# Attention with layer norm and a top-2 mixture-of-experts feed-forward layer

A Trainium2 kernel in raw Bass, and a series of changes to it. Each change is traced through the code, then its result is given.

The printed constants fit 32 batches of 256 tokens and 8 experts, which gives 64 blocks of sorted rows, 28 expert pairs, 156 items and 78 steps of two items. A first pipelined loop computes attention, normalisation and routing per batch, and stores the rows to DRAM. The Vector engine then sorts tokens by expert pair and fills `act_tab`, `pe_tab` and `ve_tab`, which name the expert and block of every item. In the second loop the Pool engine gathers blocks, the Scalar engine copies blocks and weights and applies Silu, the Tensor engine runs `up` and `down`, the Vector engine multiplies and accumulates into `rows_all`, and finished blocks are normalised and scattered out. Counted semaphores order the engines, and `steps` unrolls the ends of each loop around a `Fori` of four steps per trip.

## The inputs

The reference program's inputs, by name, type and shape:

~~~text
L0_attn_x: float32 [32, 256, 128]
L0_attn_W_qkv: float32 [384, 128]
L0_ffn_gate_w: float32 [8, 128]
L0_ffn_w1: float32 [8, 128, 256]
L0_ffn_w2: float32 [8, 256, 128]
L0_ffn_w3: float32 [8, 128, 256]
~~~

## The kernel

This version passes the check below. Parts that the changes do not touch are left out, as marked.

~~~python
from contextlib import ExitStack
import concourse.bass as bass
from concourse import mybir
F32 = mybir.dt.float32
BF16 = mybir.dt.bfloat16
I32 = mybir.dt.int32
U32 = mybir.dt.uint32
ALU = mybir.AluOpType
ACT = mybir.ActivationFunctionType
X = mybir.AxisListType.X
P = 128
EPS = 1e-5
class At:
    def __init__(self, quarter, offset):
        self.quarter, self.offset = quarter, offset
    def __add__(self, n):
        return At(self.quarter, self.offset + n)
    def __sub__(self, n):
        return At(self.quarter, self.offset - n)
    @property
    def number(self):
        return self.quarter * 4 + self.offset
    @property
    def slot(self):
        return self.offset % 4
    @property
    def half(self):
        return self.offset % 2
    @property
    def turn(self):
        return self.quarter + self.offset // 4
    def valid(self, count):
        return not isinstance(self.quarter, int) or 0 <= self.number < count
def wait(engine, semaphore, value):
    if not isinstance(value, int) or value > 0:
        engine.wait_ge(semaphore, value)
def steps(engine, first_whole, last_whole, last, step):
    turns = (last_whole + 1 - first_whole) // 4
    for n in range(first_whole):
        step(At(0, n))
    with engine.Fori(0, turns) as turn:
        for n in range(4):
            step(At(turn, first_whole + n))
    for n in range(first_whole + 4 * turns, last + 1):
        step(At(0, n))
def pair_path(experts):
    path, start = [], 1
    for a in range(experts - 1):
        rest = [b for b in range(a + 1, experts) if b != start]
        path += [(a, b) for b in [start] + rest]
        start = path[-1][1] if path[-1][1] > a + 1 else experts - 1
    assert len(set(path)) == experts * (experts - 1) // 2
    assert all(set(p) & set(q) for p, q in zip(path, path[1:]))
    return path
def attention_moe(nc, x, w_qkv, gate_w, w1, w2, w3, out):
    BATCHES, N, D = x.shape
    E, _, H = w1.shape
    C = N // P
    TILES = BATCHES * C
    TOKENS = BATCHES * N
    K = 2
    HC = H // P
    PATH = pair_path(E)
    PAIRS = len(PATH)
    ROW = D + E + 1
    TAG = D + E
    BLOCKS = TOKENS // P
    ITEMS = (K * BLOCKS + PAIRS - 1 + 1) // 2 * 2
    DONE_LAG = PAIRS // 2 + 1
    GROUP = 8
    SCALE = float(D) ** -0.5
    WE = 2 * H
# ... lines 73 to 77 left out
    rows_dram = nc.dram_tensor("rows", [TOKENS, ROW], F32, kind="Internal").ap()
    row_tiles = rows_dram.rearrange("(b c p) r -> b p c r", p=P, c=C)
    with ExitStack() as ctx:
        def sb(name, shape, dt=F32):
            return ctx.enter_context(nc.sbuf_tensor(name, shape, dt))
        def sem(name):
            return ctx.enter_context(nc.semaphore(name))
        def sems(name, n):
            return [sem(f"{name}{i}") for i in range(n)]
# ... lines 87 to 101 left out
        slot_f = sb("slot_f", [P, BLOCKS])
        edge_i = sb("edge_i", [P, 1], I32)
        lane_i = sb("lane_i", [P, 1], I32)
        edge_f = sb("edge_f", [P, 2])
        eps_col = sb("eps_col", [P, C])
# ... lines 107 to 114 left out
        w13 = sb("w13", [P, E, 2, H])
        w2s = sb("w2s", [P, E, WE])
        xin = sb("xin", [P, 4, C, D])
        xT = sb("xT", [P, 2, N])
# ... lines 119 to 127 left out
        rstd = sb("rstd", [P, 2, C])
        x1 = sb("x1", [P, 4, C, ROW])
        x1T = sb("x1T", [P, 2, N])
        top = sb("top", [P, 2, C, 8])
# ... lines 132 to 150 left out
        pos_f = sb("pos_f", [P, TILES])
        pos_i = sb("pos_i", [P, TILES], I32)
        posrow_i = sb("posrow_i", [P, TILES], I32)
        posrow = sb("posrow", [P, TILES])
        posblk_i = sb("posblk_i", [P, TILES], I32)
        posblk = sb("posblk", [P, TILES])
        rowhot = sb("rowhot", [P, 2, GROUP, P], BF16)
        blkhot = sb("blkhot", [P, 2, GROUP, BLOCKS], BF16)
        blktok = sb("blktok", [P, 2, GROUP, 2, BLOCKS], BF16)
        tiles_bf = sb("tiles_bf", [P, TILES], BF16)
        lane_f = sb("lane_f", [P, 1])
        sorted_f = sb("sorted_f", [P, BLOCKS])
        below = sb("below", [BLOCKS, PAIRS])
        inside = sb("inside", [BLOCKS, PAIRS])
        among = sb("among", [BLOCKS, E, PAIRS])
        active = sb("active", [BLOCKS, E])
        scan = sb("scan", [BLOCKS, E], BF16)
        cells = sb("cells", [BLOCKS, E])
        past = sb("past", [BLOCKS, ITEMS, E])
        npast = sb("npast", [BLOCKS, ITEMS], BF16)
        cell_i = sb("cell_i", [1, ITEMS], I32)
        blk_i = sb("blk_i", [1, ITEMS], I32)
        exp_i = sb("exp_i", [1, ITEMS], I32)
        pe_tab = sb("pe_tab", [1, ITEMS + 2, 2], I32)
        ve_tab = sb("ve_tab", [1, ITEMS + 2, 2], I32)
        act_tab = sb("act_tab", [1, ITEMS], I32)
        rows_all = sb("rows_all", [P, BLOCKS + 1, ROW])
        xT_all = sb("xT_all", [P, BLOCKS + 1, P])
        row_in = sb("row_in", [P, 4, ROW])
        w_now = sb("w_now", [P, 2, WE])
        act1 = sb("act1", [P, 2, HC * P])
        gated = sb("gated", [P, 4, HC * P])
        stats2 = sb("stats2", [P, 2, 6])
        mv2 = sb("mv2", [P, 4, 2])
        rstd2 = sb("rstd2", [P, 4, 1])
        res = sb("res", [P, 4, D])
        token = sb("token", [P, 4, 1], U32)
        aim_at = sb("aim_at", [P, 4, 1], U32)
        rows_flat = rows_all[:].rearrange("p b r -> p (b r)")
        xT_flat = xT_all[:].rearrange("p b t -> p (b t)")
        w13_flat = w13[:].rearrange("p e j h -> p (e j h)")
        w2_flat = w2s[:].rearrange("p e c -> p (e c)")
        bank = [ctx.enter_context(nc.psum_tensor(f"bank{i}", [P, 512], F32)) for i in range(8)]
# ... lines 194 to 202 left out
        y_ps = [bank[2], bank[3], bank[4], bank[5]]
        blkT_ps = [bank[6], bank[7]]
        w_loaded = sem("w_loaded")
        e_loaded = sem("e_loaded")
# ... lines 207 to 251 left out
        count_ready = sem("count_ready")
        table = sem("table")
        rowhot_ready = sem("rowhot_ready")
        blkhot_ready = sem("blkhot_ready")
        tiles_put = sem("tiles_put")
        lanes_put = sem("lanes_put")
        group_done = sem("group_done")
        scan_ready = sem("scan_ready")
        blocks_before = sem("blocks_before")
        npast_ready = sem("npast_ready")
        cells_ready = sem("cells_ready")
        aimed = sem("aimed")
        items_known = sem("items_known")
        gathered = sems("gathered", 4)
        turned = sem("turned")
        blkT_kept = sem("blkT_kept")
        w_placed = sem("w_placed")
        h_ready = sem("h_ready")
        act_ready = sem("act_ready")
        gated_ready = sem("gated_ready")
        y_ready = sem("y_ready")
        summed = sem("summed")
        stats2_ready = sem("stats2_ready")
        mv2_ready = sem("mv2_ready")
        rstd2_ready = sem("rstd2_ready")
        res_ready = sem("res_ready")
        stored = sems("stored", 4)
        POOL_CONSTANTS = 12 + PAIRS
        WHOLE = (6, 29)
        LAST = BATCHES - 1 + 5
        STEPS = ITEMS // 2
        WHOLE2 = (DONE_LAG + 2, BLOCKS - 5)
        LAST2 = BLOCKS - 1 + DONE_LAG + 2
        def load_values(engine, registers, table, tops):
            engine.load(registers, table)
            return [nc.s_assert_within(engine.snap(r), 0, top, skip_runtime_bounds_check_because=
                                       "an item's expert is below E, its block at most BLOCKS")
                    for r, top in zip(registers, tops)]
        TOP_EXPERT = (E - 1) * WE
        TOP_BLOCK = BLOCKS * P
        TOP_COLUMN = BLOCKS * ROW
        block = ctx.enter_context(nc.Block())
        @block.sync
        def _(sp):
            sp.dma_start(w_in[:], w_qkv.rearrange("(j e) d -> e j d", e=P)).then_inc(w_loaded, 16)
            sp.dma_start(gate_in[:], gate_w).then_inc(w_loaded, 16)
            def load(b):
                wait(sp, hid_ready, (b - 3).number)
                sp.dma_start(xin[:, b.slot], x_tiles[b.number]).then_inc(x_loaded[b.slot], 16)
            def keep(b):
                sp.wait_ge(scored, (b + 1).number)
                sp.dma_start(row_tiles[b.number], x1[:, b.slot]).then_inc(rows_stored[b.slot], 16)
            def step(i):
                if (i + 2).valid(BATCHES):
                    load(i + 2)
                if (i - 5).valid(BATCHES):
                    keep(i - 5)
                if isinstance(i.quarter, int) and i.number == 2:
                    sp.dma_start(w13[:, :, 0, :], w1.rearrange("e d h -> d e h")).then_inc(e_loaded, 16)
                if isinstance(i.quarter, int) and i.number == 4:
                    sp.dma_start(w13[:, :, 1, :], w3.rearrange("e d h -> d e h")).then_inc(e_loaded, 16)
                if isinstance(i.quarter, int) and i.number == 5:
                    for c in range(HC):
                        sp.dma_start(w2s[:, :, c * D:(c + 1) * D],
# ... lines 316 to 320 left out
        def _(pool):
# ... lines 322 to 330 left out
            pool.iota(expert_i[:], [[1, E]], 0, 0).then_inc(made, 1)
            pool.iota(item_i[:], [[1, ITEMS]], 0, 0).then_inc(made, 1)
            pool.iota(slot_i[:], [[P, BLOCKS]], 0, 1).then_inc(made, 1)
            pool.iota(edge_i[:], [[0, 1]], 0, P).then_inc(made, 1)
# ... lines 335 to 339 left out
            def deviation(b):
                pool.wait_ge(mv_ready, (b + 1).number * C)
                pool.tensor_tensor(var[:, 0:C], mv[:, b.half, :, 1], eps_col[:, 0:C], ALU.add).then_inc(var_ready, 1)
                pool.wait_ge(var_ready, (b + 1).number)
                pool.tensor_tensor(rstd[:, b.half, :], var[:, 0:C], minus_half[:, 0:C], ALU.pow)\
                    .then_inc(rstd_ready, 1)
            def score_rows(b):
                pool.wait_ge(rtotal_ready, (b + 1).number)
                pool.tensor_tensor(chosen[:], onehot[:, b.slot, :, 0, :], onehot[:, b.slot, :, 1, :], ALU.add)\
                    .then_inc(chosen_ready, 1)
                pool.wait_ge(chosen_ready, (b + 1).number)
                pool.tensor_tensor(weight[:], chosen[:], expd[:, b.slot], ALU.mult).then_inc(weight_ready, 1)
                pool.wait_ge(weight_ready, (b + 1).number)
                pool.tensor_tensor(x1[:, b.slot, :, D:D + E], weight[:],
                                   rtotal[:, b.slot, :, None].broadcast_to([P, C, E]), ALU.mult)\
                    .then_inc(scored, 1)
            def see(b):
                pool.wait_ge(pairhot_ready, (b + 1).number)
                at = 2 * b.half
                pool.tensor_tensor(seen[:, at + 1], seen[:, at], pairhot[:, b.slot, 0], ALU.add)\
                    .then_inc(seen_ready, 1)
                pool.wait_ge(seen_ready, b.number * C + 1)
                pool.tensor_tensor(seen[:, (at + 2) % 4], seen[:, at + 1], pairhot[:, b.slot, 1], ALU.add)\
                    .then_inc(seen_ready, 1)
            def keep_pairs(b):
                pool.tensor_tensor(pairhot_all[:, bass.ds(b.number * C, C), :], pairhot[:, b.slot],
                                   pairhot[:, b.slot], ALU.mult).then_inc(pairs_kept, 1)
            def step(i):
                if (i - 2).valid(BATCHES):
                    deviation(i - 2)
                if (i - 4).valid(BATCHES):
                    see(i - 4)
                if (i - 5).valid(BATCHES):
                    score_rows(i - 5)
                    keep_pairs(i - 5)
# ... lines 375 to 377 left out
            for g in range(TILES // GROUP):
                pool.wait_ge(blkhot_ready, g + 1)
                pool.tensor_tensor(blktok[:, g % 2, :, 0, :], blkhot[:, g % 2],
                                   tiles_bf[:, g * GROUP:(g + 1) * GROUP, None].broadcast_to([P, GROUP, BLOCKS]),
                                   ALU.mult).then_inc(tiles_put, 1)
            for s in range(4):
                pool.wait_ge(rows_stored[s], BATCHES // 4 * 16)
            def gather(n):
                pool.wait_ge(aimed, (n + 1).number)
                pool.sem_inc(pool_turns)
                pool.indirect_dma_start(
                    out=row_in[:, n.slot, :], out_offset=None, in_=rows_dram,
                    in_offset=bass.IndirectOffsetOnAxis(ap=aim_at[:, n.slot, :], axis=0))\
                    .then_inc(gathered[n.slot], 16)
            def deviation2(f):
                pool.wait_ge(mv2_ready, (f + 1).number)
                pool.tensor_tensor(var[:, 0:1], mv2[:, f.slot, 1:2], eps_col[:, 0:1], ALU.add).then_inc(var2_ready, 1)
                pool.wait_ge(var2_ready, (f + 1).number)
                pool.tensor_tensor(rstd2[:, f.slot, :], var[:, 0:1], minus_half[:, 0:1], ALU.pow)\
                    .then_inc(rstd2_ready, 1)
            def scatter_out(f):
                pool.wait_ge(res_ready, (f + 1).number)
                pool.sem_inc(pool_turns)
                pool.indirect_dma_start(
                    out=out_rows, in_=res[:, f.slot, :], in_offset=None,
                    out_offset=bass.IndirectOffsetOnAxis(ap=token[:, f.slot, :], axis=0))\
                    .then_inc(stored[f.slot], 16)
            def step2(m):
                if (m + 4).valid(BLOCKS):
                    gather(m + 4)
                if (m - DONE_LAG - 2).valid(BLOCKS):
                    scatter_out(m - DONE_LAG - 2)
                if (m - DONE_LAG).valid(BLOCKS):
                    deviation2(m - DONE_LAG)
            for n in range(4):
                gather(At(0, n))
            steps(pool, *WHOLE2, LAST2, step2)
            for s in range(4):
                pool.wait_ge(stored[s], BLOCKS // 4 * 16)
        @block.scalar
        def _(act):
            act.preload_act_table(ACT.Exp)
            act.wait_ge(prep_ps, 1)
            act.activation(wqk[:], bank[0][:, 0:D], ACT.Copy, scale=SCALE).then_inc(prep_sb, 1)
            act.wait_ge(prep_ps, 2)
            act.activation(wvT[:], bank[1][:, 0:D], ACT.Copy).then_inc(prep_sb, 1)
            act.wait_ge(prep_ps, 3)
            act.activation(gateT[:], bank[2][:, 0:E], ACT.Copy).then_inc(prep_sb, 1)
            act.wait_ge(made_v, 3)
            def keep_xT(b):
                act.wait_ge(xT_ready, (b + 1).number)
                act.activation(xT[:, b.half], xT_ps, ACT.Copy).then_inc(xT_kept, 1)
            def keep_yv(b):
                act.wait_ge(yv_ready, (b + 1).number)
                act.activation(yv[:, b.half].rearrange("p j n -> p (j n)"), yv_ps, ACT.Copy)\
                    .then_inc(yv_kept, 1)
            def exponent(b):
                act.wait_ge(nmax_ready, (b + 1).number)
                for c in range(C):
                    act.activation(prob[:, b.half, c, :], s_ps[:, c, :], ACT.Exp,
                                   bias=nmax[:, b.half, c:c + 1],
                                   accum_out=psum_[:, b.half, c:c + 1]).then_inc(prob_ready, 1)
            def keep_pT(b):
                act.wait_ge(pT_ready, (b + 1).number)
                act.activation(probT[:, b.half], pT_ps, ACT.Copy).then_inc(pT_kept, 1)
            def keep_x1T(b):
                act.wait_ge(x1T_ready, (b + 1).number)
                act.activation(x1T[:, b.half], x1T_ps, ACT.Copy).then_inc(x1T_kept, 1)
                act.activation(x1[:, b.slot, :, TAG], slot_f[:, bass.ds(b.number * C, C)], ACT.Copy)
            def exponent_logits(b):
                act.wait_ge(shifted_ready, (b + 1).number)
                for c in range(C):
                    act.activation(expd[:, b.slot, c, :], shifted[:, b.half, c, :], ACT.Exp,
                                   accum_out=total[:, b.slot, c:c + 1]).then_inc(expd_ready, 1)
# ... lines 452 to 457 left out
                    keep_yv(i)
                if (i - 3).valid(BATCHES):
                    keep_x1T(i - 3)
                if (i - 1).valid(BATCHES):
                    keep_pT(i - 1)
                if (i + 1).valid(BATCHES):
                    keep_xT(i + 1)
            keep_xT(At(0, 0))
            steps(act, *WHOLE, LAST, step)
            act.preload_act_table(ACT.Silu)
            for g in range(TILES // GROUP):
                act.wait_ge(blkhot_ready, g + 1)
                act.activation(blktok[:, g % 2, :, 1, :], blkhot[:, g % 2], ACT.Copy, scale=lane_f[:, 0:1])\
                    .then_inc(lanes_put, 1)
            def keep_block(n):
                act.activation(xT_all[:, bass.ds(n.number, 1), :], blkT_ps[n.half][:, None, 0:P], ACT.Copy)\
                    .then_inc(blkT_kept, 1)
                act.activation(rows_all[:, bass.ds(n.number, 1), :], row_in[:, n.slot, None, :], ACT.Copy)
            def silu(m, k):
                act.wait_ge(h_ready, (m.number * 2) + (k + 1))
                act.activation(act1[:, k], h_ps[k][:, 0:HC * P], ACT.Silu).then_inc(act_ready, 1)
            def place_w(k, expert):
                act.activation(w_now[:, k], w13_flat[:, bass.ds(expert, WE)], ACT.Copy).then_inc(w_placed, 1)
            experts = [act.alloc_register(f"expert{k}") for k in range(2)]
            def step2(m):
                if (m + 1).valid(STEPS):
                    expert = load_values(act, experts, act_tab[0:1, bass.ds((m + 1).number * 2, 2)],
                                         [TOP_EXPERT] * 2)
                for k in range(2):
                    if m.valid(STEPS):
                        silu(m, k)
                    if (m + 1).valid(STEPS):
                        place_w(k, expert[k])
                if (m + 2).valid(BLOCKS):
                    keep_block(m + 2)
            for n in range(2):
                act.wait_ge(turned, n + 1)
                keep_block(At(0, n))
            act.wait_ge(e_loaded, 16 * (2 + HC))
            act.wait_ge(items_known, 1)
            expert = load_values(act, experts, act_tab[0:1, 0:2], [TOP_EXPERT] * 2)
            for k in range(2):
                place_w(k, expert[k])
            steps(act, *WHOLE2, LAST2, step2)
        @block.tensor
        def _(pe):
            pe.wait_ge(w_loaded, 32)
            pe.wait_ge(made, 2)
            pe.matmul(bank[0][:, 0:D], w_in[:, 0, :], w_in[:, 1, :], start=True, stop=True).then_inc(prep_ps, 1)
            pe.transpose(bank[1][:, 0:D], w_in[:, 2, :], ident[:]).then_inc(prep_ps, 1)
            pe.transpose(bank[2][:, 0:E], gate_in[:, :], ident[0:E, 0:E]).then_inc(prep_ps, 1)
            pe.wait_ge(prep_sb, 3)
            pe.wait_ge(made, 5)
            pe.wait_ge(made_v, 1)
            def turn_x(b):
                pe.wait_ge(x_loaded[b.slot], 16 * (b.turn + 1))
                for c in range(C):
                    ins = pe.transpose(xT_ps[:, c * P:(c + 1) * P], xin[:, b.slot, c, :], ident[:])
                ins.then_inc(xT_ready, 1)
            def project(b):
                pe.wait_ge(xT_kept, (b + 1).number)
                pe.matmul(yv_ps[:, 0:N], wqk[:], xT[:, b.half, :], start=True, stop=True)
                for c in range(C):
                    ins = pe.matmul(yv_ps[:, N + c * D:N + (c + 1) * D], xT[:, b.half, c * P:(c + 1) * P],
                                    wvT[:], start=True, stop=True)
                ins.then_inc(yv_ready, 1)
            def weigh(b):
                pe.wait_ge(pT_kept, (b + 1).number)
                wait(pe, hid_ready, b.number)
                for c in range(C):
                    for m in range(C):
                        ins = pe.matmul(o_ps[:, c, :], probT[:, b.half, m, c * P:(c + 1) * P],
                                        yv[:, b.half, 1, m * D:(m + 1) * D], start=(m == 0), stop=(m == C - 1))
                ins.then_inc(o_ready, 1)
            def turn_x1(b):
                pe.wait_ge(x1_ready, (b + 1).number)
                for c in range(C):
                    ins = pe.transpose(x1T_ps[:, c * P:(c + 1) * P], x1[:, b.slot, c, 0:D], ident[:])
                ins.then_inc(x1T_ready, 1)
            def turn_prob(b):
                pe.wait_ge(prob_ready, (b + 1).number * C)
                for m in range(C):
                    for c in range(C):
                        ins = pe.transpose(pT_ps[:, m, c * P:(c + 1) * P],
                                           prob[:, b.half, c, m * P:(m + 1) * P], ident[:])
                ins.then_inc(pT_ready, 1)
            def score_(b):
                pe.wait_ge(yv_kept, (b + 1).number)
                for c in range(C):
                    ins = pe.matmul(s_ps[:, c, :], yv[:, b.half, 0, c * P:(c + 1) * P], xT[:, b.half, :],
                                    start=True, stop=True)
                ins.then_inc(s_ready, 1)
            def rank(b):
                pe.wait_ge(seen_ready, (b + 1).number * C)
                pe.matmul(rank_ps.rearrange("p c e -> p (c e)"), before[:],
                          pairhot[:, b.slot].rearrange("p c e -> p (c e)"), start=True, stop=False)
                at = 2 * b.half
                pe.matmul(rank_ps.rearrange("p c e -> p (c e)"), ones[:],
                          seen[:, at:at + C].rearrange("p c e -> p (c e)"), start=False, stop=True)\
                    .then_inc(rank_ready, 1)
            def route(b):
                pe.wait_ge(x1T_kept, (b + 1).number)
                wait(pe, best_ready, b.number)
                for c in range(C):
                    ins = pe.matmul(logit_ps[:, c, :], x1T[:, b.half, c * P:(c + 1) * P], gateT[:],
                                    start=True, stop=True)
                ins.then_inc(logit_ready, 1)
# ... lines 565 to 601 left out
            pe.wait_ge(npast_ready, 1)
            pe.matmul(bank[1][0:1, 0:ITEMS], ones[0:BLOCKS, 0:1], npast[:], start=True, stop=True)\
                .then_inc(cells_ready, 1)
            def turn_block(n):
                pe.wait_ge(gathered[n.slot], 16 * (n.turn + 1))
                pe.transpose(blkT_ps[n.half][:, 0:P], row_in[:, n.slot, 0:D], ident[:]).then_inc(turned, 1)
            def up(m, k, column):
                wait(pe, gated_ready, m.number * 2 + (k - 1))
                pe.wait_ge(w_placed, m.number * 2 + (k + 1))
                for c in range(2 * HC):
                    ins = pe.matmul(h_ps[k][:, c * P:(c + 1) * P],
                                    w_now[:, k, c * P:(c + 1) * P],
                                    xT_flat[:, bass.ds(column, P)], start=True, stop=True)
                ins.then_inc(h_ready, 1)
            def down(m, k, expert):
                at = 2 * m.half + k
                for c in range(HC):
                    ins = pe.matmul(y_ps[at][:, 0:D], gated[:, at, c * P:(c + 1) * P],
                                    w2_flat[:, c * D:][:, bass.ds(expert, D)], start=(c == 0), stop=(c == HC - 1))
                ins.then_inc(y_ready, 1)
            items = [pe.alloc_register(f"item{k}_{what}") for k in range(2) for what in ("expert", "column")]
            def step2(m):
                if m.valid(STEPS + 1):
                    value = load_values(pe, items, pe_tab[:].rearrange("o i j -> o (i j)")[
                        0:1, bass.ds(m.number * 4, 4)], [TOP_EXPERT, TOP_BLOCK] * 2)
                if m.valid(STEPS):
                    pe.wait_ge(blkT_kept, (m + 1).number if (m + 1).valid(BLOCKS + 1) else BLOCKS)
                if (m + 2).valid(BLOCKS):
                    turn_block(m + 2)
                for k in range(2):
                    if m.valid(STEPS):
                        up(m, k, value[2 * k + 1])
                    if (m - 1).valid(STEPS):
                        if not m.valid(STEPS):
                            pe.wait_ge(gated_ready, ITEMS - 1 + k)
                        down(m - 1, k, value[2 * k])
            turn_block(At(0, 0))
            turn_block(At(0, 1))
            pe.wait_ge(items_known, 2)
            steps(pe, *WHOLE2, LAST2, step2)
        @block.vector
        def _(ve):
            ve.memset(seen[:], 0.0).then_inc(made_v, 1)
            ve.memset(zeros[:], 0.0)
            ve.memset(one_i[:], 1)
            ve.memset(rows_all[:, BLOCKS, :], 0.0)
            ve.memset(xT_all[:, BLOCKS, :], 0.0)
            ve.memset(pe_tab[:], 0)
            ve.memset(ve_tab[:], 0).then_inc(made_v, 1)
            ve.wait_ge(made, POOL_CONSTANTS)
            ve.wait_ge(made_v, 2)
            ve.tensor_copy(slot_f[:], slot_i[:]).then_inc(made_v, 1)
            ve.tensor_copy(item_f[:], item_i[:])
            ve.tensor_copy(tiles_bf[:], item_i[:, 0:TILES])
            ve.tensor_copy(lane_f[:], lane_i[:])
            ve.tensor_copy(expert_f[:], expert_i[:])
            ve.tensor_copy(code_f[:], code_i[:])
            ve.tensor_copy(edge_f[:, 0:1], edge_i[:])
            ve.tensor_scalar(edge_f[:, 1:2], edge_i[:], float(P), None, ALU.add)
            ve.tensor_tensor(bit_i[:], one_i[:], expert_i[:], ALU.logical_shift_left)
            ve.tensor_tensor(has_i[:], code_i[:, None, :].broadcast_to([P, E, PAIRS]),
                             expert_i[:, :, None].broadcast_to([P, E, PAIRS]), ALU.logical_shift_right)\
                .then_inc(made_v, 1)
            ve.wait_ge(made_v, 4)
# ... lines 666 to 670 left out
            def row_max(b):
                ve.wait_ge(s_ready, (b + 1).number)
                ve.tensor_reduce(nmax[:, b.half, :], s_ps, X, ALU.max, negate=True).then_inc(nmax_ready, 1)
            def choose_a(b):
                if isinstance(b.quarter, int) and b.number == 0:
                    ve.wait_ge(logit_ready, 1)
                for c in range(C):
                    ins = ve.max(top[:, b.half, c, :], logit_ps[:, c, :])
                ins.then_inc(top_ready, 1)
            def choose_b(b):
                ve.wait_ge(top_ready, (b + 1).number)
                ve.tensor_tensor(shifted[:, b.half], logit_ps,
                                 top[:, b.half, :, 0:1].broadcast_to([P, C, E]), ALU.subtract)\
                    .then_inc(shifted_ready, 1)
                for c in range(C):
                    ins = ve.max_index(best[:, b.half, c, :], top[:, b.half, c, :], logit_ps[:, c, :])
                ins.then_inc(best_ready, 1)
            def choose_c(b):
                ve.wait_ge(best_ready, (b + 1).number)
                ve.tensor_tensor(onehot[:, b.slot], expert_f[:, None, None, :].broadcast_to([P, C, K, E]),
                                 best[:, b.half, :, 0:K, None].broadcast_to([P, C, K, E]),
                                 ALU.is_equal).then_inc(onehot_ready, 1)
            def choose_d(b):
                ve.wait_ge(onehot_ready, (b + 1).number)
                ve.tensor_tensor(bits[:], onehot[:, b.slot], bit_f[:, None, None, :].broadcast_to([P, C, K, E]),
                                 ALU.mult).then_inc(bits_ready, 1)
            def choose_e(b):
                ve.wait_ge(bits_ready, (b + 1).number)
                ve.tensor_reduce(code[:], bits[:].rearrange("p c k e -> p c (k e)"), X, ALU.add)\
                    .then_inc(code_ready, 1)
            def choose_f(b):
                ve.wait_ge(code_ready, (b + 1).number)
                ve.tensor_tensor(pairhot[:, b.slot], code_f[:, None, :].broadcast_to([P, C, PAIRS]),
                                 code[:, :, None].broadcast_to([P, C, PAIRS]), ALU.is_equal)\
                    .then_inc(pairhot_ready, 1)
            def place_a(b):
                ve.wait_ge(rank_ready, (b + 1).number)
                if (b + 1).valid(BATCHES):
                    ve.wait_ge(logit_ready, (b + 2).number)
                ve.tensor_tensor(picked[:], rank_ps, pairhot[:, b.slot], ALU.mult).then_inc(picked_ready, 1)
            def place_b(b):
                ve.wait_ge(picked_ready, (b + 1).number)
                ve.tensor_reduce(rank_all[:, bass.ds(b.number * C, C)], picked[:], X, ALU.add)\
                    .then_inc(ranked, 1)
            def invert_total(b):
                ve.wait_ge(expd_ready, (b + 1).number * C)
                ve.reciprocal(rtotal[:, b.slot], total[:, b.slot]).then_inc(rtotal_ready, 1)
            def residual_a(b):
                if not (b + 1).valid(BATCHES):
                    ve.wait_ge(prob_ready, BATCHES * C)
                ve.reciprocal(rinv[:, b.half], psum_[:, b.half]).then_inc(rinv_ready, 1)
# ... lines 722 to 730 left out
            def statistics(b):
                ve.wait_ge(hid_ready, (b + 1).number)
                for c in range(C):
                    ve.bn_stats(stats[:, c, :], hid[:, b.half, c, :]).then_inc(stats_ready, 1)
            def aggregate(b):
                for c in range(C):
                    ve.bn_aggr(mv[:, b.half, c, :], stats[:, c, :]).then_inc(mv_ready, 1)
            def normalise(b):
                ve.wait_ge(rstd_ready, (b + 1).number)
                wait(ve, rows_stored[b.slot], b.turn * 16)
                for c in range(C):
                    ins = ve.tensor_scalar(x1[:, b.slot, c, 0:D], hid[:, b.half, c, :],
                                           mv[:, b.half, c, 0:1], rstd[:, b.half, c:c + 1],
                                           ALU.subtract, ALU.mult)
                ins.then_inc(x1_ready, 1)
# ... lines 746 to 779 left out
            made_steps = [0]
            def tabled(ins):
                made_steps[0] += 1
                ins.then_inc(table, 1)
                ve.wait_ge(table, made_steps[0])
            ve.wait_ge(count_ready, 1)
            tabled(ve.tensor_copy(count[:], bank[6][:, 0:PAIRS]))
            tabled(ve.tensor_tensor_scan(upto[:], count[:], zeros[:], 0.0, ALU.add, ALU.add))
            tabled(ve.tensor_tensor(start[:], upto[:], count[:], ALU.subtract))
            ve.wait_ge(pairs_kept, BATCHES)
            ve.wait_ge(ranked, BATCHES)
            tabled(ve.tensor_tensor(started[:], pairhot_all[:], start[:, None, :].broadcast_to([P, TILES, PAIRS]),
                                    ALU.mult))
            tabled(ve.tensor_reduce(pos_f[:], started[:], X, ALU.add))
            tabled(ve.tensor_tensor(pos_i[:], pos_f[:], rank_all[:], ALU.add))
            ve.tensor_scalar(posblk_i[:], pos_i[:], P.bit_length() - 1, None, ALU.logical_shift_right)
            tabled(ve.tensor_scalar(posrow_i[:], pos_i[:], P - 1, None, ALU.bitwise_and))
            ve.tensor_copy(posblk[:], posblk_i[:])
            tabled(ve.tensor_copy(posrow[:], posrow_i[:]))
            for g in range(TILES // GROUP):
                wait(ve, group_done, g - 1)
# ... lines 801 to 806 left out
            ve.wait_ge(group_done, TILES // GROUP)
            tabled(ve.tensor_copy(sorted_f[:], bank[2][:, BLOCKS:2 * BLOCKS]))
            tabled(ve.scalar_tensor_tensor(out=sorted_f[:], in0=bank[2][:, 0:BLOCKS], scalar=float(P),
                                           in1=sorted_f[:], op0=ALU.mult, op1=ALU.add))
            def aim(n):
                ve.tensor_scalar(aim_at[:, n.slot, :], sorted_f[:, bass.ds(n.number, 1)], 1.0, None, ALU.mult)\
                    .then_inc(aimed, 1)
            for n in range(4):
                aim(At(0, n))
            tabled(ve.tensor_scalar(below[:], start[0:BLOCKS], edge_f[0:BLOCKS, 1:2], None, ALU.is_lt))
            tabled(ve.scalar_tensor_tensor(out=inside[:], in0=upto[0:BLOCKS], scalar=edge_f[0:BLOCKS, 0:1],
                                           in1=below[:], op0=ALU.is_gt, op1=ALU.mult))
            tabled(ve.tensor_tensor(among[:], has_f[0:BLOCKS], inside[:, None, :].broadcast_to([BLOCKS, E, PAIRS]),
                                    ALU.mult))
            tabled(ve.tensor_reduce(active[:], among[:], X, ALU.max))
            ve.tensor_tensor_scan(scan[:], active[:], zeros[0:BLOCKS, 0:E], 0.0, ALU.add, ALU.add)\
                .then_inc(scan_ready, 1)
            ve.wait_ge(scan_ready, 1)
            ve.wait_ge(blocks_before, 1)
            tabled(ve.tensor_tensor(cells[:], scan[:], bank[0][0:BLOCKS, 0:1].broadcast_to([BLOCKS, E]), ALU.add))
            tabled(ve.tensor_tensor(past[:], cells[:, None, :].broadcast_to([BLOCKS, ITEMS, E]),
                                    item_f[0:BLOCKS, :, None].broadcast_to([BLOCKS, ITEMS, E]), ALU.is_le))
            with nc.allow_low_precision(reason="counts up to 8"):
                ve.tensor_reduce(npast[:], past[:], X, ALU.add).then_inc(npast_ready, 1)
            ve.wait_ge(cells_ready, 1)
            tabled(ve.tensor_copy(cell_i[:], bank[1][0:1, 0:ITEMS]))
            ve.tensor_scalar(act_tab[:], cell_i[:], E - 1, WE.bit_length() - 1,
                             ALU.bitwise_and, ALU.logical_shift_left).then_inc(items_known, 1)
            ve.tensor_scalar(exp_i[:], cell_i[:], E - 1, None, ALU.bitwise_and)
            tabled(ve.tensor_scalar(blk_i[:], cell_i[:], E.bit_length() - 1, None, ALU.logical_shift_right))
            ve.tensor_copy(pe_tab[:, 2:, 0], act_tab[:])
            ve.tensor_scalar(pe_tab[:, 0:ITEMS, 1], blk_i[:], float(P), None, ALU.mult).then_inc(items_known, 1)
            tabled(ve.tensor_scalar(ve_tab[:, 2:, 0], blk_i[:], float(ROW), None, ALU.mult))
            tabled(ve.scalar_tensor_tensor(out=ve_tab[:, 2:, 1], in0=exp_i[:], scalar=float(D),
                                           in1=ve_tab[:, 2:, 0], op0=ALU.add, op1=ALU.add))
            def multiply(m, k):
                ve.wait_ge(act_ready, m.number * 2 + (k + 1))
                ve.tensor_tensor(gated[:, 2 * m.half + k], act1[:, k], h_ps[k][:, HC * P:2 * HC * P], ALU.mult)\
                    .then_inc(gated_ready, 1)
            def add_up(m, k, column, score):
                ve.wait_ge(y_ready, m.number * 2 + (k + 1))
                wait(ve, summed, m.number * 2 + k)
                rows = rows_flat[:, bass.ds(column, D)]
                ve.scalar_tensor_tensor(out=rows, in0=y_ps[2 * m.half + k][:, 0:D],
                                        scalar=rows_flat[:, bass.ds(score, 1)], in1=rows,
                                        op0=ALU.mult, op1=ALU.add).then_inc(summed, 1)
            def statistics2(f):
                if f.valid(BLOCKS) and isinstance(f.quarter, int) and f.number + DONE_LAG > STEPS:
                    ve.wait_ge(summed, ITEMS)
                else:
                    ve.wait_ge(summed, (f + DONE_LAG).number * 2)
                ve.bn_stats(stats2[:, f.half, :], rows_all[:, bass.ds(f.number, 1), 0:D].rearrange("p o d -> p (o d)"))\
                    .then_inc(stats2_ready, 1)
            def finish(f):
                ve.wait_ge(rstd2_ready, (f + 1).number)
                wait(ve, stored[f.slot], f.turn * 16)
                ve.tensor_scalar(token[:, f.slot, :], rows_flat[:, bass.ds(f.number * ROW + TAG, 1)], 1.0, None,
                                 ALU.mult)
                ve.tensor_scalar(res[:, f.slot, :], rows_flat[:, bass.ds(f.number * ROW, D)],
                                 mv2[:, f.slot, 0:1], rstd2[:, f.slot, :], ALU.subtract, ALU.mult)\
                    .then_inc(res_ready, 1)
            def aggregate2(f):
                ve.bn_aggr(mv2[:, f.slot, :], stats2[:, f.half, :]).then_inc(mv2_ready, 1)
            items = [ve.alloc_register(f"item{k}_{what}") for k in range(2) for what in ("column", "score")]
            def step2(m):
                if (m - 1).valid(STEPS):
                    value = load_values(ve, items, ve_tab[:].rearrange("o i j -> o (i j)")[
                        0:1, bass.ds(m.number * 4, 4)], [TOP_COLUMN, TOP_COLUMN + ROW - 1] * 2)
                for k in range(2):
                    if m.valid(STEPS):
                        multiply(m, k)
                    if k == 0 and (m + 4).valid(BLOCKS):
                        aim(m + 4)
                    if (m - 1).valid(STEPS):
                        add_up(m - 1, k, value[2 * k], value[2 * k + 1])
                if (m - DONE_LAG).valid(BLOCKS):
                    statistics2(m - DONE_LAG)
                    ve.wait_ge(stats2_ready, (m - DONE_LAG + 1).number)
                if (m - DONE_LAG - 1).valid(BLOCKS):
                    finish(m - DONE_LAG - 1)
                if (m - DONE_LAG).valid(BLOCKS):
                    aggregate2(m - DONE_LAG)
            steps(ve, *WHOLE2, LAST2, step2)
_INS = ["L0_attn_x", "L0_attn_W_qkv", "L0_ffn_gate_w", "L0_ffn_w1", "L0_ffn_w2", "L0_ffn_w3"]
def kernel(**inputs):
    import numpy as _np
    import concourse.bacc as _bacc
    from concourse import mybir as _mybir
    from concourse.bass_utils import run_bass_kernel_spmd as _run
    nc = _bacc.Bacc("TRN2", target_bir_lowering=False, num_devices=1)
    arrays, args = {}, []
    for name in _INS:
        a = _np.ascontiguousarray(inputs[name])
        arrays[f"in_{name}_dram"] = a
        args.append(nc.dram_tensor(f"in_{name}_dram", a.shape, _mybir.dt.from_np(a.dtype), kind="ExternalInput").ap())
    shape = inputs["L0_attn_x"].shape
    args.append(nc.dram_tensor("out_0_dram", shape, _mybir.dt.float32, kind="ExternalOutput").ap())
# ... lines 904 to 907 left out
~~~

## The check

Each version is built for the chip and then run in the instruction-level simulator with its race detector on. The run must end, and the outputs must be finite and agree with the reference within bounds. A version can fail by a data race (a PSUM bank conflict among them), a semaphore race, a deadlock, NaN or inf, wrong values, a read of memory that it has not written, or a refusal by the build. The simulator fills memory that was never written with NaN and refuses most reads of bytes that still belong to an earlier tile.

## Change 1, to the kernel above

This one passes the check and is taken as given; a later change starts from it.

~~~diff
--- before.py
+++ after.py
@@ -647,6 +647,7 @@
             ve.memset(rows_all[:, BLOCKS, :], 0.0)
             ve.memset(xT_all[:, BLOCKS, :], 0.0)
             ve.memset(pe_tab[:], 0)
+            ve.memset(act_tab[:], 0)
             ve.memset(ve_tab[:], 0).then_inc(made_v, 1)
             ve.wait_ge(made, POOL_CONSTANTS)
             ve.wait_ge(made_v, 2)
@@ -830,7 +831,7 @@
                 ve.tensor_reduce(npast[:], past[:], X, ALU.add).then_inc(npast_ready, 1)
             ve.wait_ge(cells_ready, 1)
             tabled(ve.tensor_copy(cell_i[:], bank[1][0:1, 0:ITEMS]))
-            ve.tensor_scalar(act_tab[:], cell_i[:], E - 1, WE.bit_length() - 1,
+            ve.tensor_scalar(act_tab[:, 0:ITEMS], cell_i[:], E - 1, WE.bit_length() - 1,
                              ALU.bitwise_and, ALU.logical_shift_left).then_inc(items_known, 1)
             ve.tensor_scalar(exp_i[:], cell_i[:], E - 1, None, ALU.bitwise_and)
             tabled(ve.tensor_scalar(blk_i[:], cell_i[:], E.bit_length() - 1, None, ALU.logical_shift_right))
~~~

## Change 2, on top of change 1

~~~diff
--- before.py
+++ after.py
@@ -171,9 +171,9 @@
         cell_i = sb("cell_i", [1, ITEMS], I32)
         blk_i = sb("blk_i", [1, ITEMS], I32)
         exp_i = sb("exp_i", [1, ITEMS], I32)
-        pe_tab = sb("pe_tab", [1, ITEMS + 2, 2], I32)
-        ve_tab = sb("ve_tab", [1, ITEMS + 2, 2], I32)
-        act_tab = sb("act_tab", [1, ITEMS], I32)
+        pe_tab = sb("pe_tab", [1, ITEMS + 4, 2], I32)
+        ve_tab = sb("ve_tab", [1, ITEMS + 4, 2], I32)
+        act_tab = sb("act_tab", [1, ITEMS + 2], I32)
         rows_all = sb("rows_all", [P, BLOCKS + 1, ROW])
         xT_all = sb("xT_all", [P, BLOCKS + 1, P])
         row_in = sb("row_in", [P, 4, ROW])
@@ -264,7 +264,6 @@
         items_known = sem("items_known")
         gathered = sems("gathered", 4)
         turned = sem("turned")
-        blkT_kept = sem("blkT_kept")
         w_placed = sem("w_placed")
         h_ready = sem("h_ready")
         act_ready = sem("act_ready")
@@ -280,7 +279,8 @@
         WHOLE = (6, 29)
         LAST = BATCHES - 1 + 5
         STEPS = ITEMS // 2
-        WHOLE2 = (DONE_LAG + 2, BLOCKS - 5)
+        WHOLE2 = (DONE_LAG + 3, BLOCKS - 5)
+        assert WHOLE2[0] % 2 == 0
         LAST2 = BLOCKS - 1 + DONE_LAG + 2
         def load_values(engine, registers, table, tops):
             engine.load(registers, table)
@@ -470,24 +470,24 @@
                 act.activation(blktok[:, g % 2, :, 1, :], blkhot[:, g % 2], ACT.Copy, scale=lane_f[:, 0:1])\
                     .then_inc(lanes_put, 1)
             def keep_block(n):
-                act.activation(xT_all[:, bass.ds(n.number, 1), :], blkT_ps[n.half][:, None, 0:P], ACT.Copy)\
-                    .then_inc(blkT_kept, 1)
+                act.activation(xT_all[:, bass.ds(n.number, 1), :], blkT_ps[n.half][:, None, 0:P], ACT.Copy)
                 act.activation(rows_all[:, bass.ds(n.number, 1), :], row_in[:, n.slot, None, :], ACT.Copy)
             def silu(m, k):
                 act.wait_ge(h_ready, (m.number * 2) + (k + 1))
                 act.activation(act1[:, k], h_ps[k][:, 0:HC * P], ACT.Silu).then_inc(act_ready, 1)
             def place_w(k, expert):
                 act.activation(w_now[:, k], w13_flat[:, bass.ds(expert, WE)], ACT.Copy).then_inc(w_placed, 1)
-            experts = [act.alloc_register(f"expert{k}") for k in range(2)]
+            experts = [act.alloc_register(f"expert{k}") for k in range(4)]
+            expert = []
             def step2(m):
-                if (m + 1).valid(STEPS):
-                    expert = load_values(act, experts, act_tab[0:1, bass.ds((m + 1).number * 2, 2)],
-                                         [TOP_EXPERT] * 2)
+                if m.half == 0 and (m + 1).valid(STEPS):
+                    expert[:] = load_values(act, experts, act_tab[0:1, bass.ds((m + 1).number * 2, 4)],
+                                            [TOP_EXPERT] * 4)
                 for k in range(2):
                     if m.valid(STEPS):
                         silu(m, k)
                     if (m + 1).valid(STEPS):
-                        place_w(k, expert[k])
+                        place_w(k, expert[m.half * 2 + k])
                 if (m + 2).valid(BLOCKS):
                     keep_block(m + 2)
             for n in range(2):
@@ -495,7 +495,7 @@
                 keep_block(At(0, n))
             act.wait_ge(e_loaded, 16 * (2 + HC))
             act.wait_ge(items_known, 1)
-            expert = load_values(act, experts, act_tab[0:1, 0:2], [TOP_EXPERT] * 2)
+            expert[:] = load_values(act, experts, act_tab[0:1, 0:4], [TOP_EXPERT] * 4)
             for k in range(2):
                 place_w(k, expert[k])
             steps(act, *WHOLE2, LAST2, step2)
@@ -619,22 +619,21 @@
                     ins = pe.matmul(y_ps[at][:, 0:D], gated[:, at, c * P:(c + 1) * P],
                                     w2_flat[:, c * D:][:, bass.ds(expert, D)], start=(c == 0), stop=(c == HC - 1))
                 ins.then_inc(y_ready, 1)
-            items = [pe.alloc_register(f"item{k}_{what}") for k in range(2) for what in ("expert", "column")]
+            items = [pe.alloc_register(f"item{k}_{what}") for k in range(4) for what in ("expert", "column")]
+            value = []
             def step2(m):
-                if m.valid(STEPS + 1):
-                    value = load_values(pe, items, pe_tab[:].rearrange("o i j -> o (i j)")[
-                        0:1, bass.ds(m.number * 4, 4)], [TOP_EXPERT, TOP_BLOCK] * 2)
-                if m.valid(STEPS):
-                    pe.wait_ge(blkT_kept, (m + 1).number if (m + 1).valid(BLOCKS + 1) else BLOCKS)
-                if (m + 2).valid(BLOCKS):
-                    turn_block(m + 2)
+                if m.half == 0 and m.valid(STEPS + 1):
+                    value[:] = load_values(pe, items, pe_tab[:].rearrange("o i j -> o (i j)")[
+                        0:1, bass.ds(m.number * 4, 8)], [TOP_EXPERT, TOP_BLOCK] * 4)
                 for k in range(2):
                     if m.valid(STEPS):
-                        up(m, k, value[2 * k + 1])
+                        up(m, k, value[4 * m.half + 2 * k + 1])
+                    if k == 0 and (m + 2).valid(BLOCKS):
+                        turn_block(m + 2)
                     if (m - 1).valid(STEPS):
                         if not m.valid(STEPS):
                             pe.wait_ge(gated_ready, ITEMS - 1 + k)
-                        down(m - 1, k, value[2 * k])
+                        down(m - 1, k, value[4 * m.half + 2 * k])
             turn_block(At(0, 0))
             turn_block(At(0, 1))
             pe.wait_ge(items_known, 2)
@@ -835,11 +834,11 @@
                              ALU.bitwise_and, ALU.logical_shift_left).then_inc(items_known, 1)
             ve.tensor_scalar(exp_i[:], cell_i[:], E - 1, None, ALU.bitwise_and)
             tabled(ve.tensor_scalar(blk_i[:], cell_i[:], E.bit_length() - 1, None, ALU.logical_shift_right))
-            ve.tensor_copy(pe_tab[:, 2:, 0], act_tab[:])
+            ve.tensor_copy(pe_tab[:, 2:ITEMS + 2, 0], act_tab[:, 0:ITEMS])
             ve.tensor_scalar(pe_tab[:, 0:ITEMS, 1], blk_i[:], float(P), None, ALU.mult).then_inc(items_known, 1)
-            tabled(ve.tensor_scalar(ve_tab[:, 2:, 0], blk_i[:], float(ROW), None, ALU.mult))
-            tabled(ve.scalar_tensor_tensor(out=ve_tab[:, 2:, 1], in0=exp_i[:], scalar=float(D),
-                                           in1=ve_tab[:, 2:, 0], op0=ALU.add, op1=ALU.add))
+            tabled(ve.tensor_scalar(ve_tab[:, 2:ITEMS + 2, 0], blk_i[:], float(ROW), None, ALU.mult))
+            tabled(ve.scalar_tensor_tensor(out=ve_tab[:, 2:ITEMS + 2, 1], in0=exp_i[:], scalar=float(D),
+                                           in1=ve_tab[:, 2:ITEMS + 2, 0], op0=ALU.add, op1=ALU.add))
             def multiply(m, k):
                 ve.wait_ge(act_ready, m.number * 2 + (k + 1))
                 ve.tensor_tensor(gated[:, 2 * m.half + k], act1[:, k], h_ps[k][:, HC * P:2 * HC * P], ALU.mult)\
~~~

The change loads Scalar and Tensor engine registers for two steps at once, lengthens the three tables, removes `blkT_kept`, and places `turn_block` after the first `up`. Two things are to be checked: whether `w_placed` and `h_ready` order `keep_block` against `up` and `turn_block` on `xT_all` and `blkT_ps`, and whether each index into `expert` and `value` selects its step's entries from the latest load.

`keep_block(m)` ends the Scalar engine's step m - 2; blocks 0 and 1 come before the first `place_w`. The `place_w(0, ...)` of step m - 1 raises `w_placed` to 2m + 1, which `up(m, 0, ...)` awaits. The Trainium skill's PSUM page gives ScalarE a strict FIFO, so blocks 0 to m are kept by then. Every token has two experts, so a block has at least two items, and items 2m and 2m + 1 lie in blocks up to m. `turn_block(m + 2)` follows that wait, so its bank is free. In return, `silu(m, 1)` waits for `h_ready` 2m + 2 from `up(m, 1, ...)`, issued behind `turn_block(m + 2)`; the same page has matmuls complete in program order.

An even m loads `expert` for steps m + 1 and m + 2, and `value` for rows 2m to 2m + 3. `m.half` picks the first half, then the second. The `Fori` starts at 18, so each odd step follows its load within the trip. The last loads end at word 157 of 158 and 319 of 320, tails zeroed by the memsets.

Verdict: it passes the check.

Result: the version passed the check.

## Change 3, on top of change 2

~~~diff
--- before.py
+++ after.py
@@ -264,6 +264,7 @@
         items_known = sem("items_known")
         gathered = sems("gathered", 4)
         turned = sem("turned")
+        blkT_kept = sem("blkT_kept")
         w_placed = sem("w_placed")
         h_ready = sem("h_ready")
         act_ready = sem("act_ready")
@@ -867,18 +868,19 @@
                     .then_inc(res_ready, 1)
             def aggregate2(f):
                 ve.bn_aggr(mv2[:, f.slot, :], stats2[:, f.half, :]).then_inc(mv2_ready, 1)
-            items = [ve.alloc_register(f"item{k}_{what}") for k in range(2) for what in ("column", "score")]
+            items = [ve.alloc_register(f"item{k}_{what}") for k in range(4) for what in ("column", "score")]
+            value = []
             def step2(m):
-                if (m - 1).valid(STEPS):
-                    value = load_values(ve, items, ve_tab[:].rearrange("o i j -> o (i j)")[
-                        0:1, bass.ds(m.number * 4, 4)], [TOP_COLUMN, TOP_COLUMN + ROW - 1] * 2)
+                if m.half == 0 and m.valid(STEPS + 1):
+                    value[:] = load_values(ve, items, ve_tab[:].rearrange("o i j -> o (i j)")[
+                        0:1, bass.ds(m.number * 4, 8)], [TOP_COLUMN, TOP_COLUMN + ROW - 1] * 4)
                 for k in range(2):
                     if m.valid(STEPS):
                         multiply(m, k)
                     if k == 0 and (m + 4).valid(BLOCKS):
                         aim(m + 4)
                     if (m - 1).valid(STEPS):
-                        add_up(m - 1, k, value[2 * k], value[2 * k + 1])
+                        add_up(m - 1, k, value[4 * m.half + 2 * k], value[4 * m.half + 2 * k + 1])
                 if (m - DONE_LAG).valid(BLOCKS):
                     statistics2(m - DONE_LAG)
                     ve.wait_ge(stats2_ready, (m - DONE_LAG + 1).number)
~~~

The change makes the Vector engine load `ve_tab` entries for two steps into eight registers on even steps, and declares a semaphore `blkT_kept` that nothing uses. Two things are to be checked: whether `value[4 * m.half + 2 * k]` and its neighbour give `add_up` the entries of step `m - 1` in every phase, and whether each eight-word load stays within written words of `ve_tab`.

Both `tabled` writes of `ve_tab` go to `2:ITEMS + 2`, so item i lies in row i + 2, and the items of step m - 1 lie in rows 2m and 2m + 1. An even step m loads words 4m to 4m + 7, rows 2m to 2m + 3. There `4 * m.half` is 0, and `value[2k]`, `value[2k + 1]` are the column and score of row 2m + k. An odd step uses the load of m - 1, and the offset 4 selects row 2(m - 1) + 2 + k, again row 2m + k.

The unrolled head is steps 0 to 17, the `Fori` starts at 18 and loads at n = 0 and n = 2, and the tail starts at 58. In each phase an odd step directly follows its own load.

The first load reads rows 0 to 3 and the last, at m = 78, words 312 to 319 of 320. Rows 0, 1, 158 and 159 hold the memset's zeros; the others are written by two `tabled` instructions, each followed by its `table` wait. `blkT_kept` has neither increment nor wait.

Verdict: it passes the check.

Result: the version passed the check.

## Change 4, on top of change 2

~~~diff
--- before.py
+++ after.py
@@ -487,7 +487,7 @@
                     if m.valid(STEPS):
                         silu(m, k)
                     if (m + 1).valid(STEPS):
-                        place_w(k, expert[m.half * 2 + k])
+                        place_w(k, expert[(m + 1).half * 2 + k])
                 if (m + 2).valid(BLOCKS):
                     keep_block(m + 2)
             for n in range(2):
@@ -867,18 +867,19 @@
                     .then_inc(res_ready, 1)
             def aggregate2(f):
                 ve.bn_aggr(mv2[:, f.slot, :], stats2[:, f.half, :]).then_inc(mv2_ready, 1)
-            items = [ve.alloc_register(f"item{k}_{what}") for k in range(2) for what in ("column", "score")]
+            items = [ve.alloc_register(f"item{k}_{what}") for k in range(4) for what in ("column", "score")]
+            value = []
             def step2(m):
-                if (m - 1).valid(STEPS):
-                    value = load_values(ve, items, ve_tab[:].rearrange("o i j -> o (i j)")[
-                        0:1, bass.ds(m.number * 4, 4)], [TOP_COLUMN, TOP_COLUMN + ROW - 1] * 2)
+                if m.half == 0 and m.valid(STEPS + 1):
+                    value[:] = load_values(ve, items, ve_tab[:].rearrange("o i j -> o (i j)")[
+                        0:1, bass.ds(m.number * 4, 8)], [TOP_COLUMN, TOP_COLUMN + ROW - 1] * 4)
                 for k in range(2):
                     if m.valid(STEPS):
                         multiply(m, k)
                     if k == 0 and (m + 4).valid(BLOCKS):
                         aim(m + 4)
                     if (m - 1).valid(STEPS):
-                        add_up(m - 1, k, value[2 * k], value[2 * k + 1])
+                        add_up(m - 1, k, value[4 * m.half + 2 * k], value[4 * m.half + 2 * k + 1])
                 if (m - DONE_LAG).valid(BLOCKS):
                     statistics2(m - DONE_LAG)
                     ve.wait_ge(stats2_ready, (m - DONE_LAG + 1).number)
~~~

The change makes the Vector engine load `ve_tab` entries for two steps on even steps, and indexes `expert` by `(m + 1).half` in the Scalar engine's `place_w` call. Two things are to be checked: whether the `ve_tab` entries in `value` that `add_up` receives belong to step `m - 1`, and whether `expert[(m + 1).half * 2 + k]` holds step `m + 1`'s expert given when `act_tab` is loaded.

`ve_tab` holds item i in row i + 2. On even m the eight words cover rows 2m to 2m + 3, and `4 * m.half` selects rows 2m and 2m + 1 there, and rows 2m + 2 and 2m + 3 on the odd step that follows. Each time these hold the items of the step before, so `add_up` gets the right column and score.

The Scalar engine still loads under `if m.half == 0 and (m + 1).valid(STEPS):`, from word `(m + 1).number * 2`. `expert[0]` and `expert[1]` thus belong to step m + 1, `expert[2]` and `expert[3]` to step m + 2. On even m, `(m + 1).half` is 1, so `place_w` copies the weights of step m + 2 for step m + 1. On odd m it is 0, and the entry comes from the load of m - 1, which is step m.

Step 1 therefore runs with step 2's weights, step 2 with step 1's, and so on in pairs. `down` and `add_up` still use each item's own expert. Rows are sorted through 28 expert pairs, so neighbouring steps often differ in expert, and those products are wrong.

Verdict: it gives wrong values.

Result: the version gave wrong values.

~~~text
output 0 (32, 256, 128): relative error 2.162e-01 (under 2e-2 is asked for); farthest at (3, 187, 98): 1.980668306350708 for -0.745299756526947
~~~

## Change 5, on top of change 2

~~~diff
--- before.py
+++ after.py
@@ -264,6 +264,7 @@
         items_known = sem("items_known")
         gathered = sems("gathered", 4)
         turned = sem("turned")
+        blkT_kept = sem("blkT_kept")
         w_placed = sem("w_placed")
         h_ready = sem("h_ready")
         act_ready = sem("act_ready")
@@ -470,7 +471,8 @@
                 act.activation(blktok[:, g % 2, :, 1, :], blkhot[:, g % 2], ACT.Copy, scale=lane_f[:, 0:1])\
                     .then_inc(lanes_put, 1)
             def keep_block(n):
-                act.activation(xT_all[:, bass.ds(n.number, 1), :], blkT_ps[n.half][:, None, 0:P], ACT.Copy)
+                act.activation(xT_all[:, bass.ds(n.number, 1), :], blkT_ps[n.half][:, None, 0:P], ACT.Copy)\
+                    .then_inc(blkT_kept, 1)
                 act.activation(rows_all[:, bass.ds(n.number, 1), :], row_in[:, n.slot, None, :], ACT.Copy)
             def silu(m, k):
                 act.wait_ge(h_ready, (m.number * 2) + (k + 1))
@@ -480,14 +482,14 @@
             experts = [act.alloc_register(f"expert{k}") for k in range(4)]
             expert = []
             def step2(m):
-                if m.half == 0 and (m + 1).valid(STEPS):
+                if m.half == 1 and (m + 1).valid(STEPS):
                     expert[:] = load_values(act, experts, act_tab[0:1, bass.ds((m + 1).number * 2, 4)],
                                             [TOP_EXPERT] * 4)
                 for k in range(2):
                     if m.valid(STEPS):
                         silu(m, k)
                     if (m + 1).valid(STEPS):
-                        place_w(k, expert[m.half * 2 + k])
+                        place_w(k, expert[(m + 1).half * 2 + k])
                 if (m + 2).valid(BLOCKS):
                     keep_block(m + 2)
             for n in range(2):
@@ -625,11 +627,13 @@
                 if m.half == 0 and m.valid(STEPS + 1):
                     value[:] = load_values(pe, items, pe_tab[:].rearrange("o i j -> o (i j)")[
                         0:1, bass.ds(m.number * 4, 8)], [TOP_EXPERT, TOP_BLOCK] * 4)
+                if m.half == 0 and m.valid(STEPS):
+                    pe.wait_ge(blkT_kept, (m + 2).number if (m + 2).valid(BLOCKS + 1) else BLOCKS)
+                if (m + 2).valid(BLOCKS):
+                    turn_block(m + 2)
                 for k in range(2):
                     if m.valid(STEPS):
                         up(m, k, value[4 * m.half + 2 * k + 1])
-                    if k == 0 and (m + 2).valid(BLOCKS):
-                        turn_block(m + 2)
                     if (m - 1).valid(STEPS):
                         if not m.valid(STEPS):
                             pe.wait_ge(gated_ready, ITEMS - 1 + k)
@@ -867,18 +871,19 @@
                     .then_inc(res_ready, 1)
             def aggregate2(f):
                 ve.bn_aggr(mv2[:, f.slot, :], stats2[:, f.half, :]).then_inc(mv2_ready, 1)
-            items = [ve.alloc_register(f"item{k}_{what}") for k in range(2) for what in ("column", "score")]
+            items = [ve.alloc_register(f"item{k}_{what}") for k in range(4) for what in ("column", "score")]
+            value = []
             def step2(m):
-                if (m - 1).valid(STEPS):
-                    value = load_values(ve, items, ve_tab[:].rearrange("o i j -> o (i j)")[
-                        0:1, bass.ds(m.number * 4, 4)], [TOP_COLUMN, TOP_COLUMN + ROW - 1] * 2)
+                if m.half == 0 and m.valid(STEPS + 1):
+                    value[:] = load_values(ve, items, ve_tab[:].rearrange("o i j -> o (i j)")[
+                        0:1, bass.ds(m.number * 4, 8)], [TOP_COLUMN, TOP_COLUMN + ROW - 1] * 4)
                 for k in range(2):
                     if m.valid(STEPS):
                         multiply(m, k)
                     if k == 0 and (m + 4).valid(BLOCKS):
                         aim(m + 4)
                     if (m - 1).valid(STEPS):
-                        add_up(m - 1, k, value[2 * k], value[2 * k + 1])
+                        add_up(m - 1, k, value[4 * m.half + 2 * k], value[4 * m.half + 2 * k + 1])
                 if (m - DONE_LAG).valid(BLOCKS):
                     statistics2(m - DONE_LAG)
                     ve.wait_ge(stats2_ready, (m - DONE_LAG + 1).number)
~~~

The change restores `blkT_kept` with a wait every second step, puts `turn_block` before `up`, moves Scalar engine loads to odd steps, and pairs Vector engine loads. Two things are to be checked: whether the `blkT_kept` wait is reachable and covers both steps' uses of `xT_all` and `blkT_ps`, and whether `expert[(m + 1).half * 2 + k]` holds step `m + 1`'s expert in every phase.

On even m the Tensor engine waits for `blkT_kept` at m + 2, which means blocks 0 to m + 1. `keep_block(m + 1)` ends the Scalar engine's step m - 1 and waits for nothing later than `up(m - 1, 1, ...)`, so the wait is reachable. It frees the bank for `turn_block(m + 2)` and the other bank for `turn_block(m + 3)` in the odd step. Steps m and m + 1 read blocks up to m + 1, since each block has at least two items. This place holds.

The Scalar engine now loads on odd m, for steps m + 1 and m + 2. An even step takes `expert[2 + k]` from the load one step earlier. In unrolled code that is step m + 1's expert.

The `Fori` starts at step 18, an even one, and its body is traced once. At n = 0 the list `expert` holds the values that `engine.snap(r)` took at step 17, for steps 18 and 19. Later loads in the body make new values and leave these alone. Trip 0 is right, but trips 1 to 9 place step 19's expert for steps 23, 27, up to 55. Their `up` products use the wrong weights wherever the experts differ.

Verdict: it gives wrong values.

Result: the version gave wrong values.

~~~text
output 0 (32, 256, 128): relative error 1.046e-01 (under 2e-2 is asked for); farthest at (20, 70, 118): 0.897784411907196 for -1.5782628059387207
~~~

## Change 6, on top of change 2

~~~diff
--- before.py
+++ after.py
@@ -867,18 +867,19 @@
                     .then_inc(res_ready, 1)
             def aggregate2(f):
                 ve.bn_aggr(mv2[:, f.slot, :], stats2[:, f.half, :]).then_inc(mv2_ready, 1)
-            items = [ve.alloc_register(f"item{k}_{what}") for k in range(2) for what in ("column", "score")]
+            items = [ve.alloc_register(f"item{k}_{what}") for k in range(4) for what in ("column", "score")]
+            value = []
             def step2(m):
-                if (m - 1).valid(STEPS):
-                    value = load_values(ve, items, ve_tab[:].rearrange("o i j -> o (i j)")[
-                        0:1, bass.ds(m.number * 4, 4)], [TOP_COLUMN, TOP_COLUMN + ROW - 1] * 2)
+                if m.half == 0 and m.valid(STEPS + 1):
+                    value[:] = load_values(ve, items, ve_tab[:].rearrange("o i j -> o (i j)")[
+                        0:1, bass.ds(m.number * 4, 8)], [TOP_COLUMN, TOP_COLUMN + ROW - 1] * 4)
                 for k in range(2):
                     if m.valid(STEPS):
                         multiply(m, k)
                     if k == 0 and (m + 4).valid(BLOCKS):
                         aim(m + 4)
                     if (m - 1).valid(STEPS):
-                        add_up(m - 1, k, value[2 * k], value[2 * k + 1])
+                        add_up(m - 1, k, value[4 * m.half + 2 * k], value[4 * m.half + 2 * k + 1])
                 if (m - DONE_LAG).valid(BLOCKS):
                     statistics2(m - DONE_LAG)
                     ve.wait_ge(stats2_ready, (m - DONE_LAG + 1).number)
~~~

The change makes the Vector engine load `ve_tab` entries for two steps into eight registers on each even step, keeping them in a shared list `value`. Two things are to be checked: whether every eight-word load, the first and last included, reads only written words of `ve_tab`, and whether `value`, indexed with `4 * m.half`, gives `add_up` the column and score of step `m - 1` across the `Fori` boundaries.

`ve_tab` has `ITEMS + 4` rows of two words, 320 in all, and `ve.memset(ve_tab[:], 0)` writes every one before `ve.wait_ge(made_v, 2)`. The column and score writes fill rows 2 to 157 under `tabled`, whose `table` waits precede the first load. At m = 0 the load takes words 0 to 7; rows 0 and 1 are zeros that no `add_up` uses. `m.valid(STEPS + 1)` admits 78 as the last even step, with words 312 to 319. Rows 158 and 159 are zero, inside the range that `load_values` asserts.

Row 2m + k holds item 2(m - 1) + k, because the items are shifted by two rows. On even m, `4 * m.half` is 0 and `value[2k]` is that row's column. On odd m the list stems from m - 1, and index 4 + 2k is row 2(m - 1) + 2 + k, the same 2m + k; the next word is the score.

`assert WHOLE2[0] % 2 == 0` holds with 18. Each trip of four steps loads at its first and third step, and the tail begins with a load at 58, so no odd step uses values from another trip.

Verdict: it passes the check.

Result: the version passed the check.
